# Transformer layer block with attention, convolution and sparse top-32 feed-forward

A Trainium2 kernel in raw Bass, and a series of changes to it. Each change is traced through the code, then its result is given.

The kernel runs in two phases, each a block in which every engine has its own program and a hardware loop. The first phase computes layer norm, attention, a residual, a second norm and a convolution for 16 tiles per batch, carries the last tiles of a batch into the next round through `late_tiles`, and leaves its results in DRAM scratch and the convolution's statistics in `bn_all`. The second phase takes 8 tiles per round, finds the largest 32 exponentials of two logit rows per token, and feeds the masked activations through a feed-forward product, a norm and a residual. Stages lag by 1 to 6 tiles, so the first round works on negative tile indices whose slots are set to zero beforehand. `Signal` objects order the engines: `prime` supplies the counts for tiles that no round has produced, and `at(r, i)` gives the count that means tile `i` of round `r` is done.

## The inputs

The reference program's inputs, by name, type and shape:

~~~text
L0_attn_x: float32 [4, 2048, 512]
L0_attn_Wq: float32 [512, 512]
L0_attn_bq: float32 [512]
L0_attn_Wk: float32 [512, 512]
L0_attn_bk: float32 [512]
L0_attn_Wv: float32 [512, 512]
L0_attn_bv: float32 [512]
L0_attn_Wo: float32 [512, 512]
L0_attn_bo: float32 [512]
L0_ffn_weight: float32 [512, 512]
L0_ffn_bias: float32 [512]
L0_ffn_so_conv_w: float32 [128, 4]
L0_ffn_so_conv_b: float32 [128]
L0_ffn_so_gamma: float32 [128]
L0_ffn_so_beta: float32 [128]
L0_ffn_so_lin_w: float32 [512, 128]
L0_ffn_so_lin_b: float32 [512]
L0_ffn_si_conv_w: float32 [128, 4]
L0_ffn_si_conv_b: float32 [128]
L0_ffn_si_gamma: float32 [128]
L0_ffn_si_beta: float32 [128]
L0_ffn_si_lin_w: float32 [512, 128]
L0_ffn_si_lin_b: float32 [512]
~~~

## The kernel

This version passes the check below. Parts that the changes do not touch are left out, as marked.

~~~python
from contextlib import ExitStack
import numpy as np
import concourse.bass as bass
from concourse import mybir
F32 = mybir.dt.float32
F16 = mybir.dt.float16
ALU = mybir.AluOpType
ACT = mybir.ActivationFunctionType
AX = mybir.AxisListType
P = 128
B, S, D = 4, 2048, 512
G = D // 4
C = D // P
TILES = S // P
GROUP = 4
GROUPS = TILES // GROUP
TOPK = 32
EPS = 1e-5
NEG = 10000.0
W_SCALE = 2.0 ** 8
A_SCALE = 2.0 ** 5
P_SCALE = 2.0 ** 13
QKV_DOWN = A_SCALE / (W_SCALE * W_SCALE)
S_SCALE = 1.0 / (A_SCALE * A_SCALE * float(np.sqrt(np.float32(D))))
Y_DOWN = 1.0 / P_SCALE
O_DOWN = 1.0 / (A_SCALE * W_SCALE)
L_DOWN = 1.0 / (A_SCALE * W_SCALE)
FF_SCALE = W_SCALE * W_SCALE
SIDE = 8
def chunks_of(t):
    return t // GROUP + 1
CHUNKS = sum(chunks_of(t) for t in range(TILES))
def chunk_index(t, j):
    return sum(chunks_of(u) for u in range(t)) + j
class Signal:
    def __init__(self, sem, per_round, late=0, step=1):
        self.sem, self.per, self.late, self.step = sem, per_round, late, step
    def prime(self, eng):
        eng.sem_inc(self.sem, (self.per - self.late) * self.step)
    def at(self, r, i):
        return r * (self.per * self.step) + (self.per + i + 1) * self.step
def layer_block(nc, x, wqkvo, bqk, bv, bo, ffw, ffb, linw, linb, convw, chan, ident, negid, mask, out):
    ctx = ExitStack()
    with ctx:
        def sem(name):
            return ctx.enter_context(nc.semaphore(name))
        def sig(name, per, late=0, step=1):
            return Signal(sem(name), per, late, step)
        x1_d = nc.dram_tensor("x1_scratch", [(B + 1) * TILES + GROUP, P, D], F32, kind="Internal").ap()
        h2_d = nc.dram_tensor("h2_scratch", [(B + 1) * TILES, P, D], F32, kind="Internal").ap()
        xc_d = nc.dram_tensor("xc_scratch", [(B + 1) * TILES, P, 2 * P], F32, kind="Internal").ap()
        x_t = x.rearrange("b (t p) d -> (b t) p d", p=P)
        out_t = out.rearrange("b (t p) d -> (b t) p d", p=P)
        psum = ctx.enter_context(nc.psum_tensor("psum", [P, 8, 512], F32))
        T_BANK = [psum[:, n, :] for n in (0, 1)]
        M_BANK = [psum[:, n, :] for n in (2, 3, 4, 5)]
        Y_BANK = [psum[:, n, :] for n in (6, 7)]
        def keep(name, shape, dt):
            return ctx.enter_context(nc.sbuf_tensor(name, shape, dt))
# ... lines 60 to 63 left out
        with ExitStack() as actx:
            def sa(name, shape, dt):
                return actx.enter_context(nc.sbuf_tensor(name, shape, dt))
# ... lines 67 to 107 left out
        with ExitStack() as bctx:
            def sc(name, shape, dt):
                return bctx.enter_context(nc.sbuf_tensor(name, shape, dt))
# ... lines 111 to 186 left out
        def transposes_of(i):
            return [s for s in attention_steps(i) if s[0] in ("hT", "pT", "yT")]
# ... lines 189 to 192 left out
        T_ITEMS = len(t_items)
        assert T_ITEMS % 2 == 0 and len(m_items) % 4 == 0
        t_tail = t_items[t_place["hT", 0]:]
        def t_at(signal, b, step, back=0):
            early = step[0] == "hT" and step[1] < GROUP
            return signal.at(b, t_place[step] - back - (T_ITEMS if early else 0))
# ... lines 199 to 256 left out
        def t_bank(step):
            return T_BANK[t_place[step] % 2]
        def m_bank(step):
            return M_BANK[m_place[step] % 4]
# ... lines 261 to 272 left out
        def wait_apart(eng, signal, value):
            eng.wait_ge(signal.sem, value)
            eng.sem_inc(passed, 1)
        with nc.Block() as block:
# ... lines 277 to 300 left out
                def row(d, b, t):
                    return d[bass.ds(b * TILES + (TILES + t), 1)].rearrange("o p n -> (o p) n")
                def store_x1(b, t):
                    sp.wait_ge(x1_ok.sem, x1_ok.at(b, t))
                    sp.dma_start(row(x1_d, b, t), xr[:, t % 4, :]).then_inc(x1_out[t % 4].sem, 16)
                def store_h2(b, t):
                    sp.wait_ge(h2_ok.sem, h2_ok.at(b, t))
                    sp.dma_start(row(h2_d, b, t), hb[:, t % 2, :]).then_inc(h2_out[t % 2].sem, 16)
                def store_xc(b, t):
                    sp.wait_ge(x_ev.sem, x_ev.at(b, t))
                    sp.dma_start(row(xc_d, b, t), xcT[:, t % 2].rearrange("p r n -> p (r n)")) \
                        .then_inc(xc_out[t % 2].sem, 16)
                def late_stores(b, g):
                    if g == 0:
                        store_x1(b, -1)
                    if g < 3:
                        store_h2(b, g - 3)
# ... lines 318 to 358 left out
                def three(outp, n, total, stat, mov):
                    for k, (a, c) in enumerate(((0, 0), (0, 1), (1, 0))):
                        mm = nc.tensor.matmul(outp, stat(a), mov(c), start=(n == 0 and k == 0),
                                              stop=(n == total - 1 and k == 2))
                    return mm
                def take_t(b, step):
                    pe.wait_ge(t_lo.sem, t_at(t_lo, b, step, 2))
                    return t_bank(step)
# ... lines 367 to 378 left out
                def conv_transposes(b, t, bank):
                    pe.wait_ge(xc_ok.sem, xc_ok.at(b, 2 * t + 1))
                    for r in range(2):
                        mm = nc.tensor.transpose(bank[:, P * r:P * (r + 1)], xcs[:, t % 2, P * r:P * (r + 1)], idn[:])
                    mm.then_inc(x_ps.sem, 1)
# ... lines 384 to 477 left out
                def weight_hi(w):
                    act.wait_ge(w_in[w], 16)
                    nc.scalar.activation(w_hi[:, w], w_stage[:, w], ACT.Copy, scale=W_SCALE).then_inc(setup_act, 1)
                def hi_half(b, step, dst, scale):
                    act.wait_ge(t_ps.sem, t_at(t_ps, b, step))
                    src = t_bank(step)[:, 0:dst.shape[-1]] if len(dst.shape) == 2 else t_bank(step).rearrange("p (c n) -> p c n", c=C)
                    nc.scalar.activation(dst, src, ACT.Copy, scale=scale).then_inc(t_hi.sem, 1)
                def hi_h(b, t):
                    j = t % GROUP
                    hi_half(b, ("hT", t), hT[(t // GROUP) % 2][:, 0, :, P * j:P * (j + 1)], W_SCALE)
# ... lines 488 to 498 left out
                def hi_v(b, t):
                    act.wait_ge(v_ev.sem, v_ev.at(b, t))
                    nc.scalar.activation(v[:, 0, t, :], raw[:, t % 2, :], ACT.Relu).then_inc(v_hi.sem, 1)
                def relu_o(b, t):
                    act.wait_ge(o_ev.sem, o_ev.at(b, t))
                    nc.scalar.activation(ob[:, t % 2, :], ob[:, t % 2, :], ACT.Relu).then_inc(relu_ok.sem, 1)
                def normed(b, t):
                    act.wait_ge(rs2_ok.sem, rs2_ok.at(b, t))
                    nc.scalar.activation(ob[:, t % 2, :], ob[:, t % 2, :], ACT.Identity, bias=rs2[:, t % 2, 1:2],
                                         scale=rs2[:, t % 2, 0:1]).then_inc(n_ok.sem, 1)
# ... lines 509 to 577 left out
            def _(dve):
# ... lines 579 to 581 left out
                def weight_lo(n, w):
                    dve.wait_ge(setup_act, n + 1)
                    nc.vector.scalar_tensor_tensor(w_lo[:, w], w_stage[:, w], W_SCALE, w_hi[:, w], ALU.mult, ALU.subtract) \
                        .then_inc(setup_dve, 1)
                def lo_half(b, step, dst, hi, scale):
                    dve.wait_ge(t_hi.sem, t_at(t_hi, b, step))
                    src = t_bank(step)[:, 0:dst.shape[-1]] if len(dst.shape) == 2 else t_bank(step).rearrange("p (c n) -> p c n", c=C)
                    nc.vector.scalar_tensor_tensor(dst, src, scale, hi, ALU.mult, ALU.subtract).then_inc(t_lo.sem, 1)
                def lo_h(b, t):
                    j, h = t % GROUP, hT[(t // GROUP) % 2]
                    lo_half(b, ("hT", t), h[:, 1, :, P * j:P * (j + 1)], h[:, 0, :, P * j:P * (j + 1)], W_SCALE)
                def ln_stats(b, g, j):
                    dve.wait_ge(xg_in[j].sem, xg_in[j].at(b, g))
                    nc.vector.bn_stats(st1[:, j, :], xg[:, j, :]).then_inc(ln_stat.sem, 1)
                    wait_apart(dve, ln_stat, ln_stat.at(b, GROUP * g + j))
                    nc.vector.bn_aggr(mv1[:, g % 2, j, :], st1[:, j, :]).then_inc(ln_mv.sem, 1)
                def ln_norm(b, g):
                    dve.wait_ge(ln_rs.sem, ln_rs.at(b, g))
                    for j in range(GROUP):
                        nc.vector.tensor_scalar(xg[:, j, :], xg[:, j, :], mv1[:, g % 2, j, 0:1], rs1[:, g % 2, j:j + 1],
                                                ALU.subtract, ALU.mult).then_inc(hn_ok.sem, 1)
                def lo_kq(b, g, kind, c):
                    n = 8 * g + 4 * kind + c
                    dst = (kT, qT)[kind][:, :, c, 512 * g:512 * (g + 1)]
                    dve.wait_ge(kq_ev.sem, kq_ev.at(b, n))
                    nc.vector.tensor_tensor(dst[:, 1], raw[:, n % 2, :], dst[:, 0], ALU.subtract).then_inc(kq_lo.sem, 1)
                def bias_v(b, g, j):
                    t = GROUP * g + j
# ... lines 610 to 616 left out
                def lo_v(b, t):
                    dve.wait_ge(v_hi.sem, v_hi.at(b, t))
                    nc.vector.scalar_tensor_tensor(v[:, 1, t, :], raw[:, t % 2, :], 0.0, v[:, 0, t, :], ALU.max, ALU.subtract) \
                        .then_inc(v_lo.sem, 1)
                def bias_o(b, t):
                    dve.wait_ge(o_ps.sem, o_ps.at(b, t))
                    dve.wait_ge(x1_ok.sem, x1_ok.at(b, t - 2))
                    nc.vector.scalar_tensor_tensor(ob[:, t % 2, :], m_bank(("o", t)), O_DOWN, bo_b[:], ALU.mult, ALU.add) \
                        .then_inc(o_ev.sem, 1)
                def attention_stats(b, t):
                    dve.wait_ge(relu_ok.sem, relu_ok.at(b, t))
                    nc.vector.bn_stats(st2[:], ob[:, t % 2, :]).then_inc(st2_ok.sem, 1)
                    wait_apart(dve, st2_ok, st2_ok.at(b, t))
                    nc.vector.bn_aggr(mv2[:, t % 2, :], st2[:]).then_inc(mv2_ok.sem, 1)
                def residual_stats(b, t):
                    dve.wait_ge(x1_ok.sem, x1_ok.at(b, t))
                    nc.vector.bn_stats(st3[:], xr[:, t % 4, :]).then_inc(st3_ok.sem, 1)
                    wait_apart(dve, st3_ok, st3_ok.at(b, t))
                    nc.vector.bn_aggr(mv3[:, t % 2, :], st3[:]).then_inc(mv3_ok.sem, 1)
                def second_norm(b, t):
                    dve.wait_ge(rs3_ok.sem, rs3_ok.at(b, t))
                    dve.wait_ge(h2_out[t % 2].sem, h2_out[t % 2].at(b, t // 2 - 1))
                    dve.wait_ge(xc_ok.sem, xc_ok.at(b, 2 * t - 3))
                    nc.vector.tensor_scalar(hb[:, t % 2, :], xr[:, t % 4, :], mv3[:, t % 2, 0:1], rs3[:, t % 2, 0:1],
                                            ALU.subtract, ALU.mult).then_inc(h2_ok.sem, 1)
                def convolution(b, t, r):
                    dve.wait_ge(h2_ok.sem, h2_ok.at(b, t))
                    dve.wait_ge(xc_ok.sem, xc_ok.at(b, 2 * t + r - 1))
                    nc.vector.tensor_tensor(prod[:], hb[:, t % 2, :], cw_b[:, r, :], ALU.mult).then_inc(pr_ok.sem, 1)
                    dve.wait_ge(pr_ok.sem, pr_ok.at(b, 2 * t + r))
                    dve.wait_ge(x_ps.sem, x_ps.at(b, t - 2))
                    nc.vector.tensor_reduce(xcs[:, t % 2, P * r:P * (r + 1)], prod[:].rearrange("p (g f) -> p g f", f=4),
                                            AX.X, ALU.add).then_inc(xc_ok.sem, 1)
                def conv_stats(b, t):
                    for r in range(2):
                        wait_apart(dve, x_ev, x_ev.at(b, t))
                        i = nc.vector.bn_stats(bn_all[:, bass.ds(b * TILES + (TILES + t), 1), r, :].rearrange("p o s -> p (o s)"),
                                               xcT[:, t % 2, r, :])
                    i.then_inc(bn_ok.sem, 1)
                def late_tiles(b, g):
                    if g == 0:
                        bias_o(b, -1)
                    if g < 3:
                        second_norm(b, g - 3)
                    if g == 0:
                        attention_stats(b, -1)
                    if g < 3:
                        for r in range(2):
                            convolution(b, g - 3, r)
                    if g < 2:
                        residual_stats(b, g - 2)
                    conv_stats(b, g - 5)
                def lo_of(b, step):
                    kind, *at = step
                    if kind == "hT":
                        lo_h(b + 1 if at[0] < GROUP else b, at[0])
                    elif kind == "yT":
                        lo_half(b, step, yT[:, 1], yT[:, 0], Y_DOWN)
                    else:
                        u, g = at
                        d = pT[:, chunk_index(u, g) % 2, :, 0:P * min(GROUP, u + 1 - GROUP * g)]
                        lo_half(b, step, d[:, 1], d[:, 0], P_SCALE)
                for j in range(GROUP):
                    ln_stats(0, 0, j)
# ... lines 681 to 768 left out
            def _(pool):
                for s in signals_of["pool"]:
                    s.prime(pool)
                nc.gpsimd.memset(expo[:], -0.5).then_inc(setup_pool, 1)
                def ln_scale(b, g):
                    wait_apart(pool, ln_mv, ln_mv.at(b, GROUP * g + GROUP - 1))
                    nc.gpsimd.tensor_scalar(ve1[:], mv1[:, g % 2, :, 1], EPS, None, ALU.add).then_inc(ln_ve.sem, 1)
                    pool.wait_ge(ln_ve.sem, ln_ve.at(b, g))
                    nc.gpsimd.tensor_tensor(rs1[:, g % 2, :], ve1[:], expo[:, 0:GROUP], ALU.pow).then_inc(ln_rs.sem, 1)
                def attention_scale(b, t):
                    m = mv2[:, t % 2, :]
                    wait_apart(pool, mv2_ok, mv2_ok.at(b, t))
                    nc.gpsimd.tensor_scalar(ve2[:], m[:, 1:2], EPS, None, ALU.add).then_inc(ve2_ok.sem, 1)
                    pool.wait_ge(ve2_ok.sem, ve2_ok.at(b, t))
                    nc.gpsimd.tensor_tensor(rs2[:, t % 2, 0:1], ve2[:], expo[:, 0:1], ALU.pow).then_inc(rsd2_ok.sem, 1)
                    wait_apart(pool, rsd2_ok, rsd2_ok.at(b, t))
                    nc.gpsimd.tensor_scalar(rs2[:, t % 2, 1:2], m[:, 0:1], rs2[:, t % 2, 0:1], -1.0, ALU.mult, ALU.mult) \
                        .then_inc(rs2_ok.sem, 1)
                def residual(b, t):
                    pool.wait_ge(n_ok.sem, n_ok.at(b, t))
                    pool.wait_ge(xr_in[t % 4].sem, xr_in[t % 4].at(b, t // 4))
                    nc.gpsimd.tensor_tensor(xr[:, t % 4, :], ob[:, t % 2, :], xr[:, t % 4, :], ALU.add).then_inc(x1_ok.sem, 1)
                def second_scale(b, t):
                    wait_apart(pool, mv3_ok, mv3_ok.at(b, t))
                    nc.gpsimd.tensor_scalar(ve3[:], mv3[:, t % 2, 1:2], EPS, None, ALU.add).then_inc(ve3_ok.sem, 1)
                    pool.wait_ge(ve3_ok.sem, ve3_ok.at(b, t))
                    nc.gpsimd.tensor_tensor(rs3[:, t % 2, :], ve3[:], expo[:, 0:1], ALU.pow).then_inc(rs3_ok.sem, 1)
                def late_tiles(b, g):
                    if g == 0:
                        attention_scale(b, -1)
                    if g < 2:
                        second_scale(b, g - 2)
                    if g == 0:
                        residual(b, -1)
                pool.wait_ge(setup_pool, 1)
                ln_scale(0, 0)
                for a in (yT, ob, xr, hb, xcs, xcT, mv2, mv3, rs2, rs3):
                    nc.gpsimd.memset(a[:], 0.0)
                nc.gpsimd.memset(bn_all[:], 0.0).then_inc(setup_pool, 1)
                pool.wait_ge(setup_pool, 2)
                with pool.Fori(0, B) as b:
                    for g in range(GROUPS):
                        if g + 1 < GROUPS:
                            ln_scale(b, g + 1)
                        late_tiles(b, g)
                    for i in range(TILES + 3):
# ... lines 815 to 824 left out
        R = B * TILES // SIDE
        def sig_b(name, per, late=0, step=1):
            return Signal(sem("b_" + name), per, late, step)
        LAG_IN, LAG_Z, LAG_STAT, LAG_NORM, LAG_OUT = 2, 3, 4, 5, 6
        TOP_STEPS = 2 * (2 * (TOPK // 8) - 1)
# ... lines 830 to 862 left out
        zneg_ok = sig_b("zneg_ok", SIDE, late=LAG_STAT)
        zsq_ok = sig_b("zsq_ok", SIDE, late=LAG_STAT)
        zvar_ok = sig_b("zvar_ok", SIDE, late=LAG_NORM)
        zrs_ok = sig_b("zrs_ok", SIDE, late=LAG_NORM)
        zsc_ok = sig_b("zsc_ok", SIDE, late=LAG_NORM)
        zn_ok = sig_b("zn_ok", SIDE, late=LAG_NORM)
        out_ok = sig_b("out_ok", SIDE, late=LAG_OUT)
        signals_b = {
            "sp": xc_in + h2_in + x1_in + out_st,
            "pe": [lg_ps, hT_ps, hm_ps, xT_ps, xm_ps, full_ps, in_ps],
            "act": [gelu_ok, xa_hi, nmx_ok, e8_ok, ex_ok, hT_hi, hT_lo, xT_hi, xT_lo, tf_ok, tin_ok, zsum_ok,
                    zneg_ok, zsq_ok, zn_ok],
            "dve": [xa_lo, mx_ok, top_ok, rden_ok],
            "pool": [sel_ok, xs_ok, t1_ok, z0_ok, z_ok, zvar_ok, zrs_ok, zsc_ok, out_ok],
        }
        L_BANK = [psum[:, n, :] for n in (0, 1)]
        HT_BANK, XT_BANK = psum[:, 2, :], psum[:, 3, :]
        F_BANK = [psum[:, n, :] for n in (4, 5)]
        I_BANK = [psum[:, n, :] for n in (6, 7)]
        OUT, IN = 0, 1
        def tile_row(r, n):
            return r * -SIDE + (B * TILES - GROUP - GROUP * (n // GROUP) + n % GROUP)
        with nc.Block() as block:
            @block.sync
            def _(sp):
                for s in signals_b["sp"]:
                    s.prime(sp)
                def load_conv(r, side):
                    if side < 2:
                        sp.wait_ge(gelu_ok.sem, gelu_ok.at(r, side - 2))
                    else:
                        sp.wait_ge(gelu_ok.sem, gelu_ok.at(r, 0))
                    rows = xc_d[bass.ds(tile_row(r, GROUP * side) + TILES, GROUP)].rearrange("t p n -> p t n")
                    sp.dma_start(xcg[:, side % 2].rearrange("p t r n -> p t (r n)"), rows).then_inc(xc_in[side % 2].sem, 16)
                def load_h2(r, n):
                    sp.wait_ge(xs_ok.sem, xs_ok.at(r, n - 4))
                    sp.wait_ge(hT_ps.sem, hT_ps.at(r, n - 4))
                    sp.dma_start(h2[:, n % 4, :], h2_d[bass.ds(tile_row(r, n) + TILES, 1)].rearrange("o p n -> (o p) n")) \
                        .then_inc(h2_in[n % 4].sem, 16)
                def load_x1(r, n):
                    sp.wait_ge(out_ok.sem, out_ok.at(r, n - 4))
                    sp.dma_start(x1[:, n % 4, :], x1_d[bass.ds(tile_row(r, n) + TILES, 1)].rearrange("o p n -> (o p) n")) \
                        .then_inc(x1_in[n % 4].sem, 16)
                def store(r, n):
                    sp.wait_ge(out_ok.sem, out_ok.at(r, n))
                    sp.dma_start(out[bass.ds(tile_row(r, n), 1)].rearrange("o p n -> (o p) n"), zn[:, n % 2, :]) \
                        .then_inc(out_st[n % 2].sem, 16)
# ... lines 910 to 933 left out
            def _(pe):
# ... lines 935 to 943 left out
                def logits(r, n):
                    group, j = (n // GROUP) % 2, n % GROUP
                    pe.wait_ge(xa_lo.sem, xa_lo.at(r, n // GROUP))
                    for s in range(2):
                        pe.wait_ge(ex_ok.sem, ex_ok.at(r, 2 * n - 2 + s))
# ... lines 949 to 951 left out
                def transposed(src, bank, signal):
# ... lines 953 to 955 left out
                    mm.then_inc(signal.sem, 1)
                def less_hi(bank, hi, signal):
                    nc.tensor.matmul(bank, nid[:], hi.rearrange("p c n -> p (c n)"), start=False, stop=True,
                                     skip_group_check=True).then_inc(signal.sem, 1)
                def product(bank, pair, signal):
                    for c in range(C):
                        mm = three(bank, c, C, lambda a: pair[:, a, c, :], lambda a: fw[:, a, c, :])
                    mm.then_inc(signal.sem, 1)
                def step(r, n, tail=False):
                    def due(lag):
                        return not tail or n - lag < 0
                    if not tail:
                        logits(r, n + 1)
                        pe.wait_ge(h2_in[n % 4].sem, h2_in[n % 4].at(r, n // 4))
                        pe.wait_ge(hT_lo.sem, hT_lo.at(r, n - 1))
                        transposed(h2[:, n % 4, :], HT_BANK, hT_ps)
                    m = n - 1
                    if due(1):
                        pe.wait_ge(hT_lo.sem, hT_lo.at(r, m))
                        pe.wait_ge(tf_ok.sem, tf_ok.at(r, m - 2))
                        product(F_BANK[m % 2], h2T[:, m % 2], full_ps)
                    if not tail:
                        pe.wait_ge(hT_hi.sem, hT_hi.at(r, n))
                        less_hi(HT_BANK, h2T[:, n % 2, 0], hm_ps)
                    if due(1):
                        pe.wait_ge(xs_ok.sem, xs_ok.at(r, m))
                        pe.wait_ge(xT_lo.sem, xT_lo.at(r, m - 1))
                        transposed(xs[:, m % 2, :], XT_BANK, xT_ps)
                    if due(LAG_IN):
                        k = n - LAG_IN
                        pe.wait_ge(xT_lo.sem, xT_lo.at(r, k))
                        pe.wait_ge(tin_ok.sem, tin_ok.at(r, k - 2))
                        product(I_BANK[k % 2], xsT[:, k % 2], in_ps)
                    if due(1):
                        pe.wait_ge(xT_hi.sem, xT_hi.at(r, m))
                        less_hi(XT_BANK, xsT[:, m % 2, 0], xm_ps)
# ... lines 992 to 1000 left out
            def _(act):
                for s in signals_b["act"]:
                    s.prime(act)
                def gelu(r, side):
                    slot = side % 2
                    act.wait_ge(xc_in[slot].sem, xc_in[slot].at(r, side // 2))
                    act.wait_ge(xa_lo.sem, xa_lo.at(r, side - 1))
                    for s in range(2):
                        i = nc.scalar.activation(xa[:, :, s, :], xcg[:, slot, :, s, :], ACT.Gelu, bias=bn_bi[:, s:s + 1],
                                                 scale=bn_sc[:, s:s + 1])
                    i.then_inc(gelu_ok.sem, 1)
                    act.wait_ge(gelu_ok.sem, gelu_ok.at(r, side))
                    act.wait_ge(lg_ps.sem, lg_ps.at(r, 2 * (GROUP * (side - 1)) - 1))
                    nc.scalar.activation(xaT[:, slot, 0].rearrange("p t s n -> p (t s n)"),
                                         xa[:].rearrange("p t s n -> p (t s n)"), ACT.Copy, scale=A_SCALE).then_inc(xa_hi.sem, 1)
                def exponentials(r, n):
                    for s in range(2):
                        i = 2 * n + s
                        act.wait_ge(mx_ok.sem, mx_ok.at(r, i))
                        nc.scalar.activation(nmx[:, s:s + 1], m8[:, s, 0:1], ACT.Copy, scale=-L_DOWN).then_inc(nmx_ok.sem, 1)
                    for s in range(2):
                        i = 2 * n + s
                        act.wait_ge(nmx_ok.sem, nmx_ok.at(r, i))
                        nc.scalar.activation(e8[:, s, :], m8[:, s, :], ACT.Exp, bias=nmx[:, s:s + 1], scale=L_DOWN) \
                            .then_inc(e8_ok.sem, 1)
                        act.wait_ge(sel_ok.sem, sel_ok.at(r, i - 8))
                        nc.scalar.activation(ex[:, n % 4, s, :], L_BANK[s], ACT.Exp, bias=nmx[:, s:s + 1], scale=L_DOWN,
                                             accum_out=den[:, n % 2, s:s + 1]).then_inc(ex_ok.sem, 1)
                def half(r, k, before, bank, dst, after):
                    act.wait_ge(before.sem, before.at(r, k))
                    nc.scalar.activation(dst, bank.rearrange("p (c n) -> p c n", c=C), ACT.Copy, scale=W_SCALE) \
                        .then_inc(after.sem, 1)
                def step(r, n, tail=False):
                    def due(lag):
                        return not tail or n - lag < 0
                    if not tail:
                        half(r, n, hT_ps, HT_BANK, h2T[:, n % 2, 0], hT_hi)
                    if due(1):
                        k = n - 1
                        act.wait_ge(full_ps.sem, full_ps.at(r, k))
                        act.wait_ge(rden_ok.sem, rden_ok.at(r, k))
                        act.wait_ge(zn_ok.sem, zn_ok.at(r, k - 8))
                        nc.scalar.activation(zz[:, k % 8, :], F_BANK[k % 2], ACT.Copy, scale=rden[:, k % 4, OUT:OUT + 1]) \
                            .then_inc(tf_ok.sem, 1)
                    if not tail:
                        half(r, n, hm_ps, HT_BANK, h2T[:, n % 2, 1], hT_lo)
                    if due(1):
                        half(r, n - 1, xT_ps, XT_BANK, xsT[:, (n - 1) % 2, 0], xT_hi)
                    if not tail:
                        exponentials(r, n + 1)
                    if due(LAG_IN):
                        k = n - LAG_IN
                        act.wait_ge(in_ps.sem, in_ps.at(r, k))
                        act.wait_ge(z0_ok.sem, z0_ok.at(r, k - 2))
                        nc.scalar.activation(t_in[:, k % 2, :], I_BANK[k % 2], ACT.Copy, scale=rden[:, k % 4, IN:IN + 1]) \
                            .then_inc(tin_ok.sem, 1)
                    if due(1):
                        half(r, n - 1, xm_ps, XT_BANK, xsT[:, (n - 1) % 2, 1], xT_lo)
                    if due(LAG_STAT):
                        k = n - LAG_STAT
                        z = zz[:, k % 8, :]
                        act.wait_ge(z_ok.sem, z_ok.at(r, k))
                        act.wait_ge(zsq_ok.sem, zsq_ok.at(r, k - 1))
                        nc.scalar.activation(junk[:], z, ACT.Copy, accum_out=zsum[:, k % 2:k % 2 + 1]).then_inc(zsum_ok.sem, 1)
                        act.wait_ge(zsum_ok.sem, zsum_ok.at(r, k))
                        nc.scalar.activation(zneg[:, k % 4:k % 4 + 1], zsum[:, k % 2:k % 2 + 1], ACT.Copy, scale=-1.0 / D) \
                            .then_inc(zneg_ok.sem, 1)
                        act.wait_ge(zneg_ok.sem, zneg_ok.at(r, k))
                        nc.scalar.activation(junk[:], z, ACT.Square, bias=zneg[:, k % 4:k % 4 + 1],
                                             accum_out=zsq[:, k % 2:k % 2 + 1]).then_inc(zsq_ok.sem, 1)
                    if due(LAG_NORM):
                        k = n - LAG_NORM
                        act.wait_ge(zsc_ok.sem, zsc_ok.at(r, k))
                        act.wait_ge(out_st[k % 2].sem, out_st[k % 2].at(r, k // 2 - 1))
                        nc.scalar.activation(zn[:, k % 2, :], zz[:, k % 8, :], ACT.Identity, bias=zsc[:, k % 2, 1:2],
                                             scale=zsc[:, k % 2, 0:1]).then_inc(zn_ok.sem, 1)
                    if not tail and n == 1:
                        gelu(r, 1)
                    if not tail and n == GROUP + 1:
                        gelu(r, 2)
                act.wait_ge(setup_b["lin"], 16 * 3)
                nc.scalar.activation(lw[:, :, 0, :], lstage[:], ACT.Copy, scale=W_SCALE).then_inc(setup_b["act"], 1)
                nc.scalar.activation(lb_raw[:], lb_raw[:], ACT.Copy, scale=W_SCALE).then_inc(setup_b["act"], 1)
                act.wait_ge(setup_b["act"], 2)
                nc.scalar.activation(lb_hi[:], lb_raw[:], ACT.Copy).then_inc(setup_b["act"], 1)
                act.wait_ge(setup_b["pool"], 5)
                gelu(0, 0)
                act.wait_ge(setup_b["ffw"], 16 * 2)
                nc.scalar.activation(fw[:, 0], wstage[:], ACT.Copy, scale=W_SCALE).then_inc(setup_b["act"], 1)
                exponentials(0, 0)
                act.wait_ge(setup_b["pool"], 6)
                act.wait_ge(setup_b["dve"], 5)
                with act.Fori(0, R) as r:
                    for n in range(SIDE):
                        step(r, n)
                for n in range(LAG_OUT):
                    step(R, n, tail=True)
            @block.vector
            def _(dve):
                for s in signals_b["dve"]:
                    s.prime(dve)
                for s in range(2):
                    i = nc.vector.bn_aggr(bn_mv[:, s, :], bn_all[:, TILES:, s, :])
                i.then_inc(setup_b["dve"], 1)
                for a in (ex[:, 3], rest[:, 1], h2T[:, 1], xsT[:, 0], zn[:, 0]):
                    nc.vector.memset(a, 0.0)
                nc.vector.memset(ones[:], -A_SCALE)
                dve.wait_ge(setup_b["act"], 1)
                nc.vector.scalar_tensor_tensor(lw[:, :, 1, :], lstage[:], W_SCALE, lw[:, :, 0, :], ALU.mult, ALU.subtract) \
                    .then_inc(setup_b["dve"], 1)
                dve.wait_ge(setup_b["act"], 3)
                nc.vector.scalar_tensor_tensor(lb[:], lb_hi[:], idn[0:2, 1:2], lb_raw[:], ALU.mult, ALU.subtract) \
                    .then_inc(setup_b["dve"], 1)
                def gelu_lo(r, side):
                    dve.wait_ge(xa_hi.sem, xa_hi.at(r, side))
                    hi, lo = (xaT[:, side % 2, a].rearrange("p t s n -> p (t s n)") for a in range(2))
                    nc.vector.scalar_tensor_tensor(lo, xa[:].rearrange("p t s n -> p (t s n)"), A_SCALE, hi, ALU.mult,
                                                   ALU.subtract).then_inc(xa_lo.sem, 1)
                def largest(r, n):
                    for s in range(2):
                        wait_apart(dve, lg_ps, lg_ps.at(r, 2 * n + s))
                        nc.vector.max(m8[:, s, :], L_BANK[s]).then_inc(mx_ok.sem, 1)
                def step(r, n):
                    first = TOP_STEPS * n
                    def remove(k, s, dst, eight, src):
                        if k == 0:
                            dve.wait_ge(ex_ok.sem, ex_ok.at(r, 2 * n + s))
                        if k == 6:
                            dve.wait_ge(sel_ok.sem, sel_ok.at(r, 2 * (n - 2) + 1))
                        wait_apart(dve, top_ok, top_ok.at(r, first + 2 * k + s - 2))
                        nc.vector.match_replace(dst, eight, src, 0.0).then_inc(top_ok.sem, 1)
                    def next_eight(k, s, dst, src):
                        wait_apart(dve, top_ok, top_ok.at(r, first + 2 * k + s - 2))
                        nc.vector.max(dst, src).then_inc(top_ok.sem, 1)
                    for s in range(2):
                        remove(0, s, cut[:, s, 0, :], e8[:, s, :], ex[:, n % 4, s, :])
                    for s in range(2):
                        next_eight(1, s, c8[:, s, 0, :], cut[:, s, 0, :])
                    for s in range(2):
                        remove(2, s, cut[:, s, 1, :], c8[:, s, 0, :], cut[:, s, 0, :])
                    dve.wait_ge(ex_ok.sem, ex_ok.at(r, 2 * n + 1))
                    nc.vector.reciprocal(rden[:, n % 4, :], den[:, n % 2, :]).then_inc(rden_ok.sem, 1)
                    largest(r, n + 1)
                    for s in range(2):
                        next_eight(3, s, c8[:, s, 1, :], cut[:, s, 1, :])
                    for s in range(2):
                        remove(4, s, cut[:, s, 0, :], c8[:, s, 1, :], cut[:, s, 1, :])
                    if n == 2:
                        gelu_lo(r, 1)
                    if n == GROUP + 2:
                        gelu_lo(r, 2)
                    for s in range(2):
                        next_eight(5, s, c8[:, s, 2, :], cut[:, s, 0, :])
                    for s in range(2):
                        remove(6, s, rest[:, n % 2, s, :], c8[:, s, 2, :], cut[:, s, 0, :])
                gelu_lo(0, 0)
                dve.wait_ge(setup_b["ffw"], 16 * 2)
                nc.vector.tensor_scalar(ffb_b[:], ffb_b[:], FF_SCALE, None, ALU.mult).then_inc(setup_b["dve"], 1)
                largest(0, 0)
                dve.wait_ge(setup_b["act"], 4)
                nc.vector.scalar_tensor_tensor(fw[:, 1], wstage[:], W_SCALE, fw[:, 0], ALU.mult, ALU.subtract) \
                    .then_inc(setup_b["dve"], 1)
                dve.wait_ge(setup_b["pool"], 6)
                with dve.Fori(0, R) as r:
                    for n in range(SIDE):
                        step(r, n)
            @block.gpsimd
            def _(pool):
                for s in signals_b["pool"]:
                    s.prime(pool)
                pool.wait_ge(setup_b["dve"], 1)
                for n, op in enumerate((
                        lambda: nc.gpsimd.tensor_scalar(bn_ve[:], bn_mv[:, :, 1], EPS, None, ALU.add),
                        lambda: nc.gpsimd.tensor_tensor(bn_ve[:], bn_ve[:], expo[:, 0:2], ALU.pow),
                        lambda: nc.gpsimd.tensor_tensor(bn_sc[:], bn_ve[:], chan_s[:, :, 1], ALU.mult),
                        lambda: nc.gpsimd.tensor_tensor(bn_bi[:], bn_mv[:, :, 0], bn_sc[:], ALU.mult),
                        lambda: nc.gpsimd.tensor_tensor(bn_bi[:], chan_s[:, :, 2], bn_bi[:], ALU.subtract))):
                    if n:
                        pool.wait_ge(setup_b["pool"], n)
                    op().then_inc(setup_b["pool"], 1)
                for a in (h2[:, 3], x1[:], zz[:, 3:7], t_in[:, 1], rden[:], zneg[:], zsc[:]):
                    nc.gpsimd.memset(a, 0.0)
                nc.gpsimd.memset(zsq[:], 0.0).then_inc(setup_b["pool"], 1)
                pool.wait_ge(setup_b["dve"], 4)
                def step(r, n, tail=False):
                    def due(lag):
                        return not tail or n - lag < 0
                    if due(1):
                        k = n - 1
                        top = TOP_STEPS * (k + 1) - 1
                        slot = k % 2
                        pool.wait_ge(top_ok.sem, top_ok.at(r, top))
                        pool.wait_ge(xs_ok.sem, xs_ok.at(r, k - 2))
                        nc.gpsimd.tensor_tensor(sel[:, slot, IN, :], ex[:, k % 4, IN, :], rest[:, slot, IN, :], ALU.subtract) \
                            .then_inc(sel_ok.sem, 1)
                        pool.wait_ge(sel_ok.sem, sel_ok.at(r, 2 * k))
                        pool.wait_ge(xT_ps.sem, xT_ps.at(r, k - 2))
                        pool.wait_ge(h2_in[k % 4].sem, h2_in[k % 4].at(r, k // 4))
                        nc.gpsimd.tensor_tensor(xs[:, slot, :], sel[:, slot, IN, :], h2[:, k % 4, :], ALU.mult).then_inc(xs_ok.sem, 1)
                        pool.wait_ge(t1_ok.sem, t1_ok.at(r, k - 2))
                        nc.gpsimd.tensor_tensor(sel[:, slot, OUT, :], ex[:, k % 4, OUT, :], rest[:, slot, OUT, :], ALU.subtract) \
                            .then_inc(sel_ok.sem, 1)
                        pool.wait_ge(sel_ok.sem, sel_ok.at(r, 2 * k + 1))
                        pool.wait_ge(tf_ok.sem, tf_ok.at(r, k))
                        nc.gpsimd.tensor_tensor(zz[:, k % 8, :], zz[:, k % 8, :], sel[:, slot, OUT, :], ALU.mult).then_inc(t1_ok.sem, 1)
                    if due(LAG_Z):
                        k = n - LAG_Z
                        z = zz[:, k % 8, :]
                        pool.wait_ge(tin_ok.sem, tin_ok.at(r, k))
                        pool.wait_ge(t1_ok.sem, t1_ok.at(r, k))
                        nc.gpsimd.tensor_tensor(z, z, t_in[:, k % 2, :], ALU.add).then_inc(z0_ok.sem, 1)
                        pool.wait_ge(z0_ok.sem, z0_ok.at(r, k))
                        nc.gpsimd.tensor_tensor(z, z, ffb_b[:], ALU.add).then_inc(z_ok.sem, 1)
                    if due(LAG_NORM):
                        k = n - LAG_NORM
                        wait_apart(pool, zsq_ok, zsq_ok.at(r, k))
                        nc.gpsimd.tensor_scalar(zvar[:], zsq[:, k % 2:k % 2 + 1], 1.0 / D, EPS * FF_SCALE * FF_SCALE, ALU.mult,
                                                ALU.add).then_inc(zvar_ok.sem, 1)
                        pool.wait_ge(zvar_ok.sem, zvar_ok.at(r, k))
                        nc.gpsimd.tensor_tensor(zsc[:, k % 2, 0:1], zvar[:], expo[:, 0:1], ALU.pow).then_inc(zrs_ok.sem, 1)
                        pool.wait_ge(zrs_ok.sem, zrs_ok.at(r, k))
                        nc.gpsimd.tensor_tensor(zsc[:, k % 2, 1:2], zneg[:, k % 4:k % 4 + 1], zsc[:, k % 2, 0:1], ALU.mult) \
                            .then_inc(zsc_ok.sem, 1)
                    if due(LAG_OUT):
                        k = n - LAG_OUT
                        pool.wait_ge(zn_ok.sem, zn_ok.at(r, k))
                        pool.wait_ge(x1_in[k % 4].sem, x1_in[k % 4].at(r, k // 4))
                        nc.gpsimd.tensor_tensor(zn[:, k % 2, :], zn[:, k % 2, :], x1[:, k % 4, :], ALU.add).then_inc(out_ok.sem, 1)
                with pool.Fori(0, R) as r:
                    for n in range(SIDE):
                        step(r, n)
                for n in range(LAG_OUT):
                    step(R, n, tail=True)
OUT_ROWS = B * TILES + 8
def kernel(**inputs):
    import concourse.bacc as bacc
    from concourse.bass_utils import run_bass_kernel_spmd
    def a(name):
        return np.asarray(inputs["L0_" + name])
    def rows(v):
        return np.ascontiguousarray(np.broadcast_to(v.reshape(1, -1), (P, v.size)))
    def columns(v):
        return v.reshape(-1, P).T
# ... lines 1244 to 1261 left out
    aps = [nc.dram_tensor(n, v.shape, mybir.dt.from_np(v.dtype), kind="ExternalInput").ap() for n, v in arrays.items()]
    out = nc.dram_tensor("out", [OUT_ROWS, P, D], F32, kind="ExternalOutput").ap()
# ... lines 1264 to 1267 left out
~~~

## The check

Each version is built for the chip and then run in the instruction-level simulator with its race detector on. The run must end, and the outputs must be finite and agree with the reference within bounds. A version can fail by a data race (a PSUM bank conflict among them), a semaphore race, a deadlock, NaN or inf, wrong values, a read of memory that it has not written, or a refusal by the build. The simulator fills memory that was never written with NaN and refuses most reads of bytes that still belong to an earlier tile.

## Change 1, to the kernel above

This one passes the check and is taken as given; a later change starts from it.

~~~diff
--- before.py
+++ after.py
@@ -658,13 +658,12 @@
                         bias_o(b, -1)
                     if g < 3:
                         second_norm(b, g - 3)
-                    if g == 0:
-                        attention_stats(b, -1)
-                    if g < 3:
                         for r in range(2):
                             convolution(b, g - 3, r)
                     if g < 2:
                         residual_stats(b, g - 2)
+                    if g == 0:
+                        attention_stats(b, -1)
                     conv_stats(b, g - 5)
                 def lo_of(b, step):
                     kind, *at = step
@@ -794,11 +793,10 @@
                     pool.wait_ge(ve3_ok.sem, ve3_ok.at(b, t))
                     nc.gpsimd.tensor_tensor(rs3[:, t % 2, :], ve3[:], expo[:, 0:1], ALU.pow).then_inc(rs3_ok.sem, 1)
                 def late_tiles(b, g):
-                    if g == 0:
-                        attention_scale(b, -1)
                     if g < 2:
                         second_scale(b, g - 2)
                     if g == 0:
+                        attention_scale(b, -1)
                         residual(b, -1)
                 pool.wait_ge(setup_pool, 1)
                 ln_scale(0, 0)
@@ -1178,7 +1176,7 @@
                     if n:
                         pool.wait_ge(setup_b["pool"], n)
                     op().then_inc(setup_b["pool"], 1)
-                for a in (h2[:, 3], x1[:], zz[:, 3:7], t_in[:, 1], rden[:], zneg[:], zsc[:]):
+                for a in (h2[:, 3], x1[:], zz[:, 2:7], t_in[:, 1], rden[:], zneg[:], zsc[:]):
                     nc.gpsimd.memset(a, 0.0)
                 nc.gpsimd.memset(zsq[:], 0.0).then_inc(setup_b["pool"], 1)
                 pool.wait_ge(setup_b["dve"], 4)
~~~

## Change 2, to the kernel above

~~~diff
--- before.py
+++ after.py
@@ -24,7 +24,7 @@
 S_SCALE = 1.0 / (A_SCALE * A_SCALE * float(np.sqrt(np.float32(D))))
 Y_DOWN = 1.0 / P_SCALE
 O_DOWN = 1.0 / (A_SCALE * W_SCALE)
-L_DOWN = 1.0 / (A_SCALE * W_SCALE)
+L_DOWN = 1.0 / W_SCALE
 FF_SCALE = W_SCALE * W_SCALE
 SIDE = 8
 def chunks_of(t):
@@ -872,8 +872,8 @@
             "pe": [lg_ps, hT_ps, hm_ps, xT_ps, xm_ps, full_ps, in_ps],
             "act": [gelu_ok, xa_hi, nmx_ok, e8_ok, ex_ok, hT_hi, hT_lo, xT_hi, xT_lo, tf_ok, tin_ok, zsum_ok,
                     zneg_ok, zsq_ok, zn_ok],
-            "dve": [xa_lo, mx_ok, top_ok, rden_ok],
-            "pool": [sel_ok, xs_ok, t1_ok, z0_ok, z_ok, zvar_ok, zrs_ok, zsc_ok, out_ok],
+            "dve": [mx_ok, top_ok, rden_ok],
+            "pool": [xa_lo, sel_ok, xs_ok, t1_ok, z0_ok, z_ok, zvar_ok, zrs_ok, zsc_ok, out_ok],
         }
         L_BANK = [psum[:, n, :] for n in (0, 1)]
         HT_BANK, XT_BANK = psum[:, 2, :], psum[:, 3, :]
@@ -1012,7 +1012,7 @@
                     act.wait_ge(gelu_ok.sem, gelu_ok.at(r, side))
                     act.wait_ge(lg_ps.sem, lg_ps.at(r, 2 * (GROUP * (side - 1)) - 1))
                     nc.scalar.activation(xaT[:, slot, 0].rearrange("p t s n -> p (t s n)"),
-                                         xa[:].rearrange("p t s n -> p (t s n)"), ACT.Copy, scale=A_SCALE).then_inc(xa_hi.sem, 1)
+                                         xa[:].rearrange("p t s n -> p (t s n)"), ACT.Copy).then_inc(xa_hi.sem, 1)
                 def exponentials(r, n):
                     for s in range(2):
                         i = 2 * n + s
@@ -1104,18 +1104,13 @@
                 i.then_inc(setup_b["dve"], 1)
                 for a in (ex[:, 3], rest[:, 1], h2T[:, 1], xsT[:, 0], zn[:, 0]):
                     nc.vector.memset(a, 0.0)
-                nc.vector.memset(ones[:], -A_SCALE)
+                nc.vector.memset(ones[:], -1.0)
                 dve.wait_ge(setup_b["act"], 1)
                 nc.vector.scalar_tensor_tensor(lw[:, :, 1, :], lstage[:], W_SCALE, lw[:, :, 0, :], ALU.mult, ALU.subtract) \
                     .then_inc(setup_b["dve"], 1)
                 dve.wait_ge(setup_b["act"], 3)
                 nc.vector.scalar_tensor_tensor(lb[:], lb_hi[:], idn[0:2, 1:2], lb_raw[:], ALU.mult, ALU.subtract) \
                     .then_inc(setup_b["dve"], 1)
-                def gelu_lo(r, side):
-                    dve.wait_ge(xa_hi.sem, xa_hi.at(r, side))
-                    hi, lo = (xaT[:, side % 2, a].rearrange("p t s n -> p (t s n)") for a in range(2))
-                    nc.vector.scalar_tensor_tensor(lo, xa[:].rearrange("p t s n -> p (t s n)"), A_SCALE, hi, ALU.mult,
-                                                   ALU.subtract).then_inc(xa_lo.sem, 1)
                 def largest(r, n):
                     for s in range(2):
                         wait_apart(dve, lg_ps, lg_ps.at(r, 2 * n + s))
@@ -1145,15 +1140,10 @@
                         next_eight(3, s, c8[:, s, 1, :], cut[:, s, 1, :])
                     for s in range(2):
                         remove(4, s, cut[:, s, 0, :], c8[:, s, 1, :], cut[:, s, 1, :])
-                    if n == 2:
-                        gelu_lo(r, 1)
-                    if n == GROUP + 2:
-                        gelu_lo(r, 2)
                     for s in range(2):
                         next_eight(5, s, c8[:, s, 2, :], cut[:, s, 0, :])
                     for s in range(2):
                         remove(6, s, rest[:, n % 2, s, :], c8[:, s, 2, :], cut[:, s, 0, :])
-                gelu_lo(0, 0)
                 dve.wait_ge(setup_b["ffw"], 16 * 2)
                 nc.vector.tensor_scalar(ffb_b[:], ffb_b[:], FF_SCALE, None, ALU.mult).then_inc(setup_b["dve"], 1)
                 largest(0, 0)
@@ -1178,9 +1168,14 @@
                     if n:
                         pool.wait_ge(setup_b["pool"], n)
                     op().then_inc(setup_b["pool"], 1)
+                def gelu_lo(r, side):
+                    pool.wait_ge(xa_hi.sem, xa_hi.at(r, side))
+                    hi, lo = (xaT[:, side % 2, a].rearrange("p t s n -> p (t s n)") for a in range(2))
+                    nc.gpsimd.tensor_tensor(lo, xa[:].rearrange("p t s n -> p (t s n)"), hi, ALU.subtract).then_inc(xa_lo.sem, 1)
                 for a in (h2[:, 3], x1[:], zz[:, 3:7], t_in[:, 1], rden[:], zneg[:], zsc[:]):
                     nc.gpsimd.memset(a, 0.0)
                 nc.gpsimd.memset(zsq[:], 0.0).then_inc(setup_b["pool"], 1)
+                gelu_lo(0, 0)
                 pool.wait_ge(setup_b["dve"], 4)
                 def step(r, n, tail=False):
                     def due(lag):
@@ -1226,6 +1221,8 @@
                         pool.wait_ge(zn_ok.sem, zn_ok.at(r, k))
                         pool.wait_ge(x1_in[k % 4].sem, x1_in[k % 4].at(r, k // 4))
                         nc.gpsimd.tensor_tensor(zn[:, k % 2, :], zn[:, k % 2, :], x1[:, k % 4, :], ALU.add).then_inc(out_ok.sem, 1)
+                    if not tail and n % GROUP == 2:
+                        gelu_lo(r, n // GROUP + 1)
                 with pool.Fori(0, R) as r:
                     for n in range(SIDE):
                         step(r, n)
~~~

The change moves `gelu_lo` from vector to gpsimd, with the priming of `xa_lo`, and drops `A_SCALE` from `xaT`, `ones` and `L_DOWN`. Two things are to be checked: whether pool reaches each `gelu_lo` without waiting on work behind the `logits` that need its `xa_lo`, and whether the unscaled halves in `xaT` keep logits consistent with `L_DOWN` and precise enough for the same top entries.

Gpsimd calls `gelu_lo` for side 1 at the end of step 2 and for side 2 at the end of step 6. Tensor needs them in `logits` of tiles 4 and 8, issued by its steps 3 and 7. Before the first call gpsimd has awaited `top_ok` of tile 1, from a vector step that also takes tile 2's logits, and `tf_ok` of tile 1, behind tile 3's logits; tiles 0 to 3 are side 0. Before the second, the tiles are 5, 6 and 7, all side 1 or older. `xa_hi` comes from scalar's steps 1 and 5. `gelu_lo(0, 0)` stands ahead of `pool.wait_ge(setup_b["dve"], 4)`, and `gelu(0, 0)` needs from pool only five counts and the priming of `xa_lo`, all issued. Priming moves with the increments.

Weights and bias keep `W_SCALE` and `ones` is -1.0, so logits carry 2^8, which `L_DOWN` undoes in `nmx`, `e8` and `ex`. `A_SCALE` is a power of two; dropping it shifts exponents and changes a half's rounding only where that half is subnormal in F16. There it still resolves steps of 2^-24, an error of at most 2^-25, float32's own rounding just below 1.

Verdict: it passes the check.

Result: the version passed the check.

## Change 3, to the kernel above

This one passes the check and is taken as given; a later change starts from it.

~~~diff
--- before.py
+++ after.py
@@ -658,13 +658,12 @@
                         bias_o(b, -1)
                     if g < 3:
                         second_norm(b, g - 3)
-                    if g == 0:
-                        attention_stats(b, -1)
-                    if g < 3:
                         for r in range(2):
                             convolution(b, g - 3, r)
                     if g < 2:
                         residual_stats(b, g - 2)
+                    if g == 0:
+                        attention_stats(b, -1)
                     conv_stats(b, g - 5)
                 def lo_of(b, step):
                     kind, *at = step
@@ -794,11 +793,10 @@
                     pool.wait_ge(ve3_ok.sem, ve3_ok.at(b, t))
                     nc.gpsimd.tensor_tensor(rs3[:, t % 2, :], ve3[:], expo[:, 0:1], ALU.pow).then_inc(rs3_ok.sem, 1)
                 def late_tiles(b, g):
-                    if g == 0:
-                        attention_scale(b, -1)
                     if g < 2:
                         second_scale(b, g - 2)
                     if g == 0:
+                        attention_scale(b, -1)
                         residual(b, -1)
                 pool.wait_ge(setup_pool, 1)
                 ln_scale(0, 0)
~~~

## Change 4, on top of change 3

~~~diff
--- before.py
+++ after.py
@@ -1158,7 +1158,6 @@
                 dve.wait_ge(setup_b["act"], 4)
                 nc.vector.scalar_tensor_tensor(fw[:, 1], wstage[:], W_SCALE, fw[:, 0], ALU.mult, ALU.subtract) \
                     .then_inc(setup_b["dve"], 1)
-                dve.wait_ge(setup_b["pool"], 6)
                 with dve.Fori(0, R) as r:
                     for n in range(SIDE):
                         step(r, n)
~~~

The change deletes the vector engine's `dve.wait_ge(setup_b["pool"], 6)` ahead of its loop in the second phase. Two things are to be checked: whether the gpsimd memset of `rden` is still ordered before the first `reciprocal` into `rden[:, 0, :]`, and whether the scalar engine's first reads of `rden` as a scale find the intended values in their slots.

Gpsimd clears `rden` in its memset list, ahead of `nc.gpsimd.memset(zsq[:], 0.0)`, which gives the sixth count on `setup_b["pool"]`; five operations before that list give the first five. Vector's first `reciprocal` writes `rden[:, 0, :]` in `step(0, 0)` after `ex_ok.at(0, 1)`. Scalar produces that count in `exponentials(0, 0)`, which stands above `act.wait_ge(setup_b["pool"], 6)`, so scalar then holds only the 5 awaited before `gelu(0, 0)`. Vector's own preamble waits on `setup_b["act"]`, `setup_b["ffw"]`, `xa_hi` and `lg_ps`, never on the sixth pool count. Five counts end before the memsets begin, so the clear and the `reciprocal` write the same columns with no order between them: a data race.

Scalar's `step(0, 0)` reads slot 3 for k = -1 and slot 2 for k = -2, where zeros are intended; scalar has passed count 6, so those hold. Slot 0 is read from n = 1 after `rden_ok.at(0, 0)`. If the memset lands after the `reciprocal`, that slot holds zeros and tile 0's products are scaled to nothing.

Verdict: it fails with a data race.

Result: the version failed with a data race.

~~~text
RaceCondition: Single-core race (core 0)
WRITE(rden) without proper synchronization with prior op WRITE(rden) which is Pool instruction #453, but this WRITE is only synchronized with Pool instructions through #448.
Prior Instruction I-8797 :  PL Memset out=[dt.float32@rden_set:[[8, 128], [1, 8]]] mode=Const constant=0 
Current Instruction I-8101 : DVE Reciprocal wait:S[b_ex_ok]>=R[DVE_tmp_8072] out=[dt.float32@rden_set:[[8, 128], [1, 2]]] in=[dt.float32@den_set:[[4, 128], [1, 2]]]  update:S[b_rden_ok]++1
~~~

## Change 5, to the kernel above

~~~diff
--- before.py
+++ after.py
@@ -665,6 +665,8 @@
                             convolution(b, g - 3, r)
                     if g < 2:
                         residual_stats(b, g - 2)
+                    if g == 0:
+                        attention_stats(b, -1)
                     conv_stats(b, g - 5)
                 def lo_of(b, step):
                     kind, *at = step
@@ -794,8 +796,6 @@
                     pool.wait_ge(ve3_ok.sem, ve3_ok.at(b, t))
                     nc.gpsimd.tensor_tensor(rs3[:, t % 2, :], ve3[:], expo[:, 0:1], ALU.pow).then_inc(rs3_ok.sem, 1)
                 def late_tiles(b, g):
-                    if g == 0:
-                        attention_scale(b, -1)
                     if g < 2:
                         second_scale(b, g - 2)
                     if g == 0:
~~~

The change adds a call of `attention_stats(b, -1)` after `residual_stats` in vector's `late_tiles`, keeping the earlier call, and removes `attention_scale(b, -1)` from pool's. Two things are to be checked: whether `st2_ok` and `mv2_ok` rise per round by the counts that `at` assumes, and whether `rs2_ok` and `rs2` are still produced for tile -1 before `normed` waits on them.

Vector now runs `attention_stats(b, -1)` twice at `g == 0`. `st2_ok` takes one count per tile, 16 per round, so `st2_ok.at(0, -1)` is 16: priming covers 15, and the first call's `bn_stats` brings the last. The second call's `bn_stats` rewrites `st2`, but its `wait_apart(dve, st2_ok, st2_ok.at(b, t))` asks for 16 again, which is already there. The following `bn_aggr` therefore reads `st2` with nothing awaiting that write. The Trainium skill (VectorE: DVE Perf Modes) says that such a read-after-write on one engine is not safe, so this is a data race on `st2`.

`rs2_ok` of tile -1 has lost its only producer. `normed(0, -1)` wants 16 with 15 primed, pool's `residual(0, -1)` waits for its `n_ok`, and any later `attention_scale` stands behind that `residual`: a deadlock as well. The race is met first, because between the two calls vector needs only tiles -2 to -5, while a deadlock shows only when every engine has stopped.

Verdict: it fails with a data race.

Result: the version failed with a data race.

~~~text
RaceCondition: Single-core race (core 0)
READ(st2) without proper synchronization with prior op WRITE(st2) which is DVE instruction #57, but this READ is only synchronized with DVE instructions through #55.
Prior Instruction I-4529 : DVE BNStats wait:S[relu_ok]>=R[DVE_tmp_4479] out=[dt.float32@st2_set:[[6, 128], [1, 6]]] in=[dt.float32@ob_set+512:[[1024, 128], [1, 512]]]  update:S[st2_ok]++1
Current Instruction I-4532 : DVE BNStatsAggregate out=[dt.float32@mv2_set+2:[[4, 128], [1, 2]]] in=[dt.float32@st2_set:[[6, 128], [1, 6]]]  update:S[mv2_ok]++1
~~~

## Change 6, on top of change 1

~~~diff
--- before.py
+++ after.py
@@ -1100,7 +1100,7 @@
                 for s in range(2):
                     i = nc.vector.bn_aggr(bn_mv[:, s, :], bn_all[:, TILES:, s, :])
                 i.then_inc(setup_b["dve"], 1)
-                for a in (ex[:, 3], rest[:, 1], h2T[:, 1], xsT[:, 0], zn[:, 0]):
+                for a in (ex[:, 3], rest[:, 1], h2T[:, 1], xsT[:, 0]):
                     nc.vector.memset(a, 0.0)
                 nc.vector.memset(ones[:], -A_SCALE)
                 dve.wait_ge(setup_b["act"], 1)
@@ -1158,7 +1158,6 @@
                 dve.wait_ge(setup_b["act"], 4)
                 nc.vector.scalar_tensor_tensor(fw[:, 1], wstage[:], W_SCALE, fw[:, 0], ALU.mult, ALU.subtract) \
                     .then_inc(setup_b["dve"], 1)
-                dve.wait_ge(setup_b["pool"], 6)
                 with dve.Fori(0, R) as r:
                     for n in range(SIDE):
                         step(r, n)
~~~

The change removes `zn[:, 0]` from the vector engine's memsets in the second phase and deletes `dve.wait_ge(setup_b["pool"], 6)` ahead of its loop. Two things are to be checked: whether `zn[:, 0]` is written before the first gpsimd add under `due(LAG_OUT)` reads it, and whether the gpsimd memset of `rden` is ordered before the first `reciprocal` into `rden[:, 0, :]`.

Gpsimd's add at n = 0 has k = -6 and reads `zn[:, 0, :]` behind `zn_ok.at(0, -6)`, which is 3 and equal to the priming 8 - 5. Scalar writes slot 1 at n = 0 and slot 0 first at n = 1. With the memset gone the add reads bytes that nothing has written through `zn`: one fault.

The memset of `rden` precedes the sixth count on `setup_b["pool"]`. Vector's first `reciprocal` into `rden[:, 0, :]` waits for `ex_ok.at(0, 1)`, issued in `exponentials(0, 0)`, where scalar has passed only `act.wait_ge(setup_b["pool"], 5)`. With vector's own wait for 6 deleted, no line orders the two writes: a data race.

The race is met first. After `ex_ok.at(0, 1)` and its own write of `fw[:, 1]`, which scalar also awaits as count 5 on `setup_b["dve"]` before its loop, vector has at most two `match_replace`, two `max` and two more `match_replace` before the `reciprocal`. The add must follow `tf_ok.at(0, -1)`, hence `logits(0, 1)`, which needs that same `ex_ok`, then a `transposed` call, four `three` calls, two activations and six earlier gpsimd instructions, a longer path.

Verdict: it fails with a data race.

Result: the version failed with a data race.

~~~text
RaceCondition: Single-core race (core 0)
WRITE(rden) without proper synchronization with prior op WRITE(rden) which is Pool instruction #453, but this WRITE is only synchronized with Pool instructions through #448.
Prior Instruction I-8796 :  PL Memset out=[dt.float32@rden_set:[[8, 128], [1, 8]]] mode=Const constant=0 
Current Instruction I-8100 : DVE Reciprocal wait:S[b_ex_ok]>=R[DVE_tmp_8071] out=[dt.float32@rden_set:[[8, 128], [1, 2]]] in=[dt.float32@den_set:[[4, 128], [1, 2]]]  update:S[b_rden_ok]++1
~~~
